# A change to a kernel

A Trainium2 kernel in raw Bass. Each change is traced through the code before it is run; then its result is given, and at the end why.

## The inputs

From the reference program:

~~~python
kernel_name = 'mk_decoder_postln_d1_seqx_r4_4f0264'
~~~

The reference program's inputs, by name, type and shape:

~~~text
x: float32 [1, 2048, 256]
ctx_1024: float32 [1, 1601, 256]
L0_attn_rotation_params: float32 [16, 16]
L0_attn_entangle_params: float32 [16, 16]
L0_xattn_Wq: float32 [256, 256]
L0_xattn_bq: float32 [256]
L0_xattn_Wk: float32 [256, 256]
L0_xattn_bk: float32 [256]
L0_xattn_Wv: float32 [256, 256]
L0_xattn_bv: float32 [256]
L0_xattn_Wo: float32 [256, 256]
L0_xattn_bo: float32 [256]
L0_ffn_weight_q: int8 [256, 256]
L0_ffn_weight_scale: float32 [256]
L0_ffn_bias: float32 [256]
~~~

## The kernel

This version passes the check below. Parts that the changes do not touch are left out, as marked.

~~~python
from contextlib import ExitStack
import math
import numpy as np
import concourse.bass as bass
from concourse import mybir
P = 128
F32 = mybir.dt.float32
BF16 = mybir.dt.bfloat16
I32 = mybir.dt.int32
ALU = mybir.AluOpType
ACT = mybir.ActivationFunctionType
AX = mybir.AxisListType
L, D, H, DH = 2048, 256, 16, 16
NT = L // P
LC = 1601
NCT = (LC + P - 1) // P
CT = D // P
ROWS = 6 * DH
KROWS = ROWS + 3
RING = 4
LOOPS = 3
UNITS = 16
AHEAD = 20
CHUNK = 512
NF = 9
EPS = 1e-5
TOPK = int(2 * math.log(L))
NEG = -3.0e38
ROUND = 1.5 * 2.0 ** 23
C1, S1, R2 = math.cos(math.pi / 8), math.sin(math.pi / 8), math.sqrt(0.5)
K_PARTS = [(0, 3, 0), (48, 2, 0), (80, 1, 0)]
Q_PARTS = [(0, 1, 0), (16, 1, 0), (32, 1, 0), (48, 1, 1), (64, 1, 1), (80, 1, 2)]
LOADS = len(K_PARTS) + len(Q_PARTS)
def tables():
    f1 = np.arange(NF)
    a, b = np.arange(P), np.arange(P)
    ang = 2 * np.pi * ((a[:, None, None] * (f1[None, :, None] + 16 * b[None, None, :])) % L) / L
    c, s = np.cos(ang), np.sin(ang)
    t1 = np.stack([c, s, -s], axis=2)
    t2 = np.stack([c.transpose(2, 1, 0), s.transpose(2, 1, 0)], axis=2)
    wt = np.where((f1 == 0) | (f1 == 8), 1.0, 2.0)
    ang16 = 2 * np.pi * ((f1[:, None] * np.arange(16)[None, :]) % 16) / 16
    w16 = np.stack([np.cos(ang16), -np.sin(ang16)], 1) * wt[:, None, None] / (L * D)
    e16 = np.stack([np.cos(ang16), np.sin(ang16)], 1) * wt[:, None, None] / L
    sgn = np.where(a < 64, 1.0, -1.0)
    sel = np.zeros((P, 68))
# ... lines 47 to 56 left out
def decoder_layer(nc, A, out):
    ctx = ExitStack()
    base = (nc.sbuf_base + 31) // 32 * 32
    KB = 1024
    names = [0]
    def sb(off, shape, dt=F32):
        names[0] += 1
        return nc.alloc_sbuf_tensor_at(f"t{names[0]}", shape, dt, offset=base + off)
    O_X, O_Y, O_KV, O_KQ = 0, 16 * KB, 32 * KB, 64 * KB
    O_SP, O_P, O_OSB, O_V = 88 * KB, 120 * KB, 136 * KB, 140 * KB
    O_T1, O_T2, O_FR, O_S = 146 * KB, 160 * KB, 170 * KB, 186 * KB
    class Region:
        def __init__(self, at, end):
            self.at, self.end = at, end
        def __call__(self, shape, dt=F32):
            size = int(np.prod(shape[1:])) * {F32: 4, BF16: 2, I32: 4}[dt]
            t = sb(self.at, shape, dt)
            self.at += (size + 31) // 32 * 32
            assert base + self.at <= base + self.end, (self.at, self.end)
            return t
# ... lines 77 to 88 left out
    o_ring = [O_KQ, O_KQ + 8 * KB, O_KQ + 16 * KB, O_Y]
    k_ring = [sb(o, [P, L], BF16) for o in o_ring]
    q_ring = [sb(o + 4 * KB, [P, L], BF16) for o in o_ring]
    probs = [sb(O_P + 2 * KB * n, [P, CHUNK]) for n in range(8)]
    o_sb = [sb(O_OSB + 2 * KB * n, [P, CHUNK]) for n in range(2)]
    v_ring = [sb(O_Y + 8 * KB + 2 * KB * b, [P, NT, 32]) for b in range(RING)]
    kv = sb(O_KV, [P, NT, 2 * D])
# ... lines 96 to 117 left out
    ones_row = small([1, P])
    mx, negm, mrest = small([P, 2, NT, 2]), small([P, NT]), small([P, NT])
    msplit, mT, recip = small([P, 8, NT], BF16), small([3 * NT, P], BF16), small([P, 2, 4, 4])
    csum, gvec, bb, extra = small([P, CT]), small([P, CT]), small([1, 1]), small([1, 1])
# ... lines 122 to 136 left out
    TILE_OF = [0, 8] + [t for n in range(1, 8) for t in (n, 16 - n)]
    GROUPS = 4
# ... lines 139 to 144 left out
    ps = ctx.enter_context(nc.psum_tensor("ps", [P, 8, CHUNK], F32))
    mx_ps = [ps[:, 0:2, :], ps[:, 2:4, :]]
    def ex_bank(c, wide):
        return ps[:, c - 2 if wide and c >= 2 else 4 + c % 2, :]
    o_ps = [ps[:, 6 + n, :] for n in range(2)]
    out_t = [ps[:, 6 + n, 0:NT * 17].rearrange("p (s c d) -> p s c d", s=4, d=17) for n in range(2)]
    mt_ps = [ps[:, 6 + n, 384:448].bitcast(BF16) for n in range(2)]
    ks = nc.dram_tensor("k_parts", [3, D, L], BF16, kind="Internal").ap()
    qs = nc.dram_tensor("q_parts", [3, D, L], BF16, kind="Internal").ap()
    sems = {}
    def S(name):
        if name not in sems:
            sems[name] = ctx.enter_context(nc.semaphore(name))
        return sems[name]
    HALF = L // 2
    PIECES = [(0, 0, slice(0, HALF)), (1, 0, slice(0, HALF)), (0, 0, slice(HALF, L)), (1, 0, slice(HALF, L)),
              (0, 1, slice(0, L)), (1, 1, slice(0, L))]
    CTX_BANKS = (4, 5, 7)
    kq_loaded = [S(f"kq_loaded{b}") for b in range(RING)]
    m_rows = [S(f"m_rows{b}") for b in range(RING)]
    parts_out = [S(f"parts_out{c}") for c in range(CT)]
    SLOT_R = {0: 0, 8: 1, 4: 2, 2: 4, 6: 5, 1: 8, 7: 9, 3: 10, 5: 11}
    SLOT_I = {4: 3, 2: 6, 6: 7, 1: 12, 7: 13, 3: 14, 5: 15}
    X_ORDER = [0, 8, 4, 1, 7, 3, 5, 2, 6]
    F_ORDER = [0, 8, 4, 2, 6, 1, 7, 3, 5]
    slot = [zs_a[:, n, :] for n in range(14)] + [zs_b[:, n, :] for n in range(16)]
    F1, F2, G1, G3, SA1, SA2, SB1, SB2 = slot[22:30]
    O = {4: c_big[:, 4, :], 1: y1[:, 4, :], 2: y1[:, 5, :], 3: y1[:, 6, :], 5: y1[:, 7, :], 6: y1[:, 8, :], 7: y1[:, 9, :]}
    SD = c_big[:, 5, :]
    block = ctx.enter_context(nc.Block())
    def load(sp, b, h):
        for r, n, m in K_PARTS:
            sp.dma_start(k_ring[b][r:r + DH * n, :], ks[m:m + n, bass.ds(h * DH, DH), :]).then_inc(kq_loaded[b], 16)
        for r, n, m in Q_PARTS:
            sp.dma_start(q_ring[b][r:r + DH * n, :], qs[m:m + n, bass.ds(h * DH, DH), :]).then_inc(kq_loaded[b], 16)
    def rows(sp, b, h):
        sp.wait_ge(S("mT_copied"), h + 1)
        sp.dma_start(q_ring[b][ROWS:KROWS, :].rearrange("p (t i) -> p t i", i=P), mT[:, :]).then_inc(m_rows[b], 16)
    @block.sync
    def _(sp):
# ... lines 185 to 191 left out
        for m in range(3):
            if m < 2:
                sp.wait_ge(S(f"part{m + 1}_ready"), 4)
            else:
                sp.wait_ge(S("part3_k"), 2)
            for r, n, first in K_PARTS:
                if first <= m < first + n:
                    sp.dma_start(k_ring[0][r + DH * m:r + DH * m + DH, :], parts[3 + m][0:DH, 0, :])\
                      .then_inc(S("first_loaded"), 16)
            if m == 2:
                sp.wait_ge(S("part3_q"), 2)
            for r, _, part in Q_PARTS:
                if part == m:
                    sp.dma_start(q_ring[0][r:r + DH, :], parts[m][0:DH, 0, :]).then_inc(S("first_loaded"), 16)
        def send_parts(c):
            for n in range(6):
                dst = ks if n >= 3 else qs
                sp.dma_start(dst[n % 3, c * P:(c + 1) * P, :], parts[n][:, c, :]).then_inc(parts_out[c], 16)
        send_parts(0)
# ... lines 211 to 229 left out
        sp.dma_start(tab_inv[:, :, :, :], A["tab_inv"]).then_inc(S("tabs_in"), 16)
        def step(it, hb, more_rows, more_loads):
            h = it * RING + hb
            if more_rows:
                rows(sp, (hb + 1) % RING, h + 1)
            if more_loads:
                sp.wait_ge(S("quads_done"), (h + 1) * UNITS + 2)
                load(sp, hb % RING, h + RING)
        with sp.Fori(0, LOOPS) as it:
            for hb in range(RING):
                step(it, hb, True, True)
        for hb in range(H - LOOPS * RING):
            h = LOOPS * RING + hb
            step(LOOPS, hb, h + 1 < H, h + RING < H)
        sp.wait_ge(S("corr_tiles"), 1)
        sp.dma_start(c_row[0:1, :].rearrange("p (t i) -> p t i", i=P), c_tiles[:, :]).then_inc(S("corr_sb"), 16)
# ... lines 246 to 249 left out
        for k in range(GROUPS):
# ... lines 251 to 254 left out
            while tiles:
                n = 2 if len(tiles) > 1 and tiles[1] == tiles[0] + 1 else 1
                r = slice(tiles[0], tiles[0] + n)
                sp.dma_start(o_v[:, r, :], x3[:, r, :]).then_inc(S("stored"), 16)
# ... lines 259 to 261 left out
    def _(pe):
        pe.sem_inc(S("quads_done"), 2)
        pe.wait_ge(S("weights_in"), 16)
        pe.wait_ge(S("cols_in"), 16)
        for e in range(CT):
            for half, (wl, wr) in enumerate(((wkT, wqT), (wvT, wo))):
                for c in range(CT):
                    pe.matmul(ps[:, e, half * D:(half + 1) * D], wl[:, c, e * P:(e + 1) * P], wr[:, c, :],
                              start=(c == 0), stop=(c == CT - 1))
        for half, (bl, wr) in enumerate(((bkc, wqT), (bvc, wo))):
            for c in range(CT):
                pe.matmul(ps[0:1, 2, half * D:(half + 1) * D], bl[:, c:c + 1], wr[:, c, :],
                          start=(c == 0), stop=(c == CT - 1))
        for e in range(CT):
            for c in range(CT):
                pe.matmul(ps[:, 3, e:e + 1], wkT[:, c, e * P:(e + 1) * P], bqc[:, c:c + 1],
                          start=(c == 0), stop=(c == CT - 1))
        for c in range(CT):
            last = pe.matmul(ps[0:1, 3, 4:5], bkc[:, c:c + 1], bqc[:, c:c + 1], start=(c == 0), stop=(c == CT - 1))
        last.then_inc(S("fold_ps"), 1)
        pe.wait_ge(S("ones_set"), 1)
        pe.wait_ge(S("fold_sb"), 3)
        pe.matmul(ps[:, 6, :], ones_row[0:1, :], bias_row[0:1, :], start=True, stop=True).then_inc(S("fold_ps"), 1)
        def context(n):
            t, half, c = n // 4, n // 2 % 2, n % 2
            if n == 0:
                pe.wait_ge(S("ctx_in"), 16)
            if n % 4 == 0 and t >= 3:
                pe.wait_ge(S("kv_sb"), t - 2)
            m = min(P, LC - t * P)
            last = pe.matmul(ps[0:m, CTX_BANKS[t % 3], half * D:(half + 1) * D], ctxT[:, c, t * P:t * P + m],
                             ab[:, c, half * D:(half + 1) * D], start=(c == 0), stop=(c == CT - 1))
            if n % 4 == 3:
                last.then_inc(S("kv_ps"), 1)
        def maxima(b, half, tile, use, n):
            if n == 0:
                pe.wait_ge(S("mx_free"), use + 1)
            k0 = half * 1024 + n * CHUNK
            ins = pe.matmul(mx_ps[half][:, n, :], q_ring[b][0:ROWS, tile * P:(tile + 1) * P],
                            k_ring[b][0:ROWS, k0:k0 + CHUNK], start=True, stop=True)
            if n == 1:
                ins.then_inc(S("mx_ready"), 1)
        def turn_maxima(h, bank):
            pe.wait_ge(S("split_ready"), h + 1)
            pe.transpose(mt_ps[bank], msplit[:, :, :].rearrange("p m t -> p (m t)"), identb[:, :])\
              .then_inc(S("mT_ready"), 1)
        def exponents(b, c, j, e, wide):
            if not wide or (j == 0 and c < 2):
                pe.wait_ge(S("probs_ready"), e + 1)
            elif j == 0:
                pe.wait_ge(S("mx_free"), 2 * H * UNITS + 2)
            else:
                pe.wait_ge(S("probs_ready"), e - 1)
            pe.matmul(ex_bank(c, wide), k_ring[b][0:KROWS, j * P:(j + 1) * P],
                      q_ring[b][0:KROWS, c * CHUNK:(c + 1) * CHUNK], start=True, stop=True).then_inc(S("scores_ready"), 1)
        def values(it, n):
            hb, j = n // UNITS, n % UNITS
            if j == 0:
                pe.wait_ge(S("mT_copied"), it * RING + hb + 1)
            pe.wait_ge(S("probs_ready"), (it * (RING * UNITS) + n) * 4 + 6)
            for c in range(4):
                last = pe.matmul(o_ps[hb % 2][32 * c:32 * c + 32, :], v_ring[hb % RING][:, j, :],
                                 probs[4 * (n % 2) + c][:, :], start=(j == 0), stop=(j == UNITS - 1))
            last.then_inc(S("quads_done"), 1)
        def turn_out(h, bank):
            pe.wait_ge(S("o_copied"), h + 1)
            for s in range(4):
                last = pe.matmul(out_t[bank][:, s, :, :], o_sb[bank][:, s * P:(s + 1) * P], sel[:, :],
                                 start=True, stop=True)
            last.then_inc(S("outt_ready"), 1)
        done = 0
        for use in range(2 * AHEAD):
            g, half = use // 2, use % 2
            if use == 0:
                pe.wait_ge(S("first_loaded"), 16 * 12)
                pe.wait_ge(S("fold_sb"), 5)
            if g == UNITS and half == 0:
                pe.wait_ge(kq_loaded[1], 16 * LOADS)
            maxima(g // UNITS, half, g % UNITS, use, 0)
            if use + 1 < 2 * AHEAD:
                maxima(g // UNITS, half, g % UNITS, use, 1)
            while done < 4 * NCT and done * (2 * UNITS) < (use + 1) * 4 * NCT:
                context(done)
                done += 1
            if use == 2 * UNITS + 1:
                pe.wait_ge(S("consts_in"), 32)
                pe.wait_ge(S("fold_sb"), 6)
                turn_maxima(0, 0)
        pe.wait_ge(S("kv_sb"), NCT)
        pe.wait_ge(S("v_set"), RING)
        pe.wait_ge(S("k_ones"), RING)
        def scores(it, n, c, wide=False):
            hb, j = n // UNITS, n % UNITS
            if j == 0 and c == 0:
                pe.wait_ge(m_rows[hb % RING], (it + hb // RING) * 16 + 16)
            exponents(hb % RING, c, j, it * (RING * UNITS * 4) + 4 * n + c, wide)
        def heads(it, count, last):
            for n in range(count * UNITS):
                hb, j = n // UNITS, n % UNITS
                h = it * RING + hb
                g = n + AHEAD
                more = not last or n + 1 < count * UNITS
                wide = last and n + 1 >= (count - 1) * UNITS
                ahead = not last or g < count * UNITS
                mb, tile, use = g // UNITS % RING, g % UNITS, (it * (RING * UNITS) + g) * 2
                if more:
                    scores(it, n + 1, 0, wide)
                if not last or g - 1 < count * UNITS:
                    maxima((g - 1) // UNITS % RING, 1, (g - 1) % UNITS, use - 1, 1)
                if more:
                    for c in range(1, 4 if wide else 2):
                        scores(it, n + 1, c, wide)
                if j == 0:
                    pe.wait_ge(S("v_ready"), h + 1)
                if j == 13 and (not last or hb + 1 < count):
                    pe.wait_ge(S("attn_ready"), h)
                    turn_maxima(h + 1, (hb + 1) % 2)
                values(it, n)
                if more and not wide:
                    scores(it, n + 1, 2)
                if ahead:
                    if tile == 0:
                        nth = it + g // UNITS // RING + (1 if mb else 0)
                        pe.wait_ge(kq_loaded[mb], nth * (16 * LOADS))
                    maxima(mb, 0, tile, use, 0)
                if more and not wide:
                    scores(it, n + 1, 3)
                if ahead:
                    maxima(mb, 0, tile, use, 1)
                    maxima(mb, 1, tile, use + 1, 0)
                if j == UNITS - 1:
                    turn_out(h, hb % 2)
        for c in range(4):
            scores(0, 0, c)
        with pe.Fori(0, LOOPS) as it:
            heads(it, RING, False)
        heads(LOOPS, H - LOOPS * RING, True)
        def forward(src, cols, f, re, im):
            yr = src[:, SLOT_R[f], cols]
            odd = f not in (0, 8)
            pe.matmul(re, tab_fwd[:, f, 0, :], yr, start=True, stop=not odd)
            if odd:
                pe.matmul(re, tab_fwd[:, f, 2, :], src[:, SLOT_I[f], cols], start=False, stop=True)
            last = pe.matmul(im, tab_fwd[:, f, 1, :], yr, start=True, stop=not odd)
            if odd:
                last = pe.matmul(im, tab_fwd[:, f, 0, :], src[:, SLOT_I[f], cols], start=False, stop=True)
            return last
        pe.wait_ge(S("tabs_in"), 32)
        pe.wait_ge(S("kvy_ready"), 1)
        pe.wait_ge(S("mx_free"), 2 * H * UNITS + 2)
        pe.wait_ge(S("csum_ready"), CT)
        for c in range(CT):
            last = pe.matmul(ps[0:1, 3, 0:1], csum[:, c:c + 1], gvec[:, c:c + 1], start=(c == 0), stop=(c == CT - 1))
        last.then_inc(S("fold_ps"), 1)
        for n, f in enumerate(X_ORDER):
            if n == 3:
                pe.wait_ge(S("fold_sb"), 7)
            if n >= 4:
                pe.wait_ge(S("kf_sb"), n - 3)
            forward(kvy, slice(0, D), f, ps[:, n % 4, 0:D], ps[:, n % 4, D:2 * D]).then_inc(S("kf_ps"), 1)
        pe.wait_ge(S("probs_ready"), H * 64 + 2)
        pe.wait_ge(S("attn_ready"), H)
        for n, f in enumerate(X_ORDER):
            if f == 0:
                pe.wait_ge(S("y1_even"), 1)
            elif f == 1:
                pe.wait_ge(S("y1_odd"), 1)
            elif f == 2:
                pe.wait_ge(S("y1_two"), 1)
            if n >= 4:
# ... lines 432 to 435 left out
        o = ps[:, 0, 0:18].rearrange("p (f m) -> p f m", m=2)
        pe.matmul(o, tab_inv[:, 0, 0, :], rj[:, :, 0:2], start=True, stop=False)
        pe.matmul(o, tab_inv[:, 0, 1, :], rj[:, :, 2:4], start=False, stop=True).then_inc(S("u_ps"), 1)
        pe.wait_ge(S("u_sb"), 1)
        pe.transpose(ps[0:18, 1, 0:P], u_sb[:, :], ident[:, :]).then_inc(S("u_ps"), 1)
        pe.wait_ge(S("u_sb"), 2)
        pe.matmul(ps[0:16, 2, 0:P], w16[:, :], uT[:, :], start=True, stop=True).then_inc(S("corr_ps"), 1)
        for n, f in enumerate(F_ORDER):
            b = 3 + n % 4
# ... lines 445 to 447 left out
        pe.wait_ge(S("wrec_ready"), 1)
        pe.matmul(ps[:, 7, 0:1], ones_row[0:1, :], wrec[0:1, :], start=True, stop=True).then_inc(S("wrec_ps"), 1)
        pe.wait_ge(S("w_turned"), 16)
        pe.matmul(ps[:, 0, 0:18], w_tiles[:, :], e16[:, :], start=True, stop=True).then_inc(S("h_ps"), 1)
        pe.wait_ge(S("h_sb"), 4)
        o = ps[:, 1, 0:18].rearrange("p (f m) -> p f m", m=2)
        pe.matmul(o, tab_fwd[:, 0, 0, :], hh[:, :, 0:2], start=True, stop=False)
        pe.matmul(o, tab_fwd[:, 0, 1, :], hh[:, :, 2:4], start=False, stop=True).then_inc(S("h_ps"), 1)
        pe.wait_ge(S("vf_sb"), 2 * NF)
        for n, f in enumerate(F_ORDER):
            pe.wait_ge(S("g_ready"), 2 * (n + 1))
            if n >= 6:
                pe.wait_ge(S("z_sb"), n - 5)
            w = D if f in (0, 8) else 2 * D
            o = ps[:, 2 + n % 6, 0:w]
            if f in (0, 8):
                pe.matmul(o, gtab[:, f, 0, :], spec[:, f, 2, :], start=True, stop=False)
                last = pe.matmul(o, gtab[:, f, 1, :], spec[:, f, 3, :], start=False, stop=True)
            else:
                pe.matmul(o, gtab[:, f, 0, :], spec[:, f, 2:4, :].rearrange("p a c -> p (a c)"), start=True, stop=False)
                last = pe.matmul(o, gtab[:, f, 1, :], spec[:, f, 3:5, :].rearrange("p a c -> p (a c)"),
                                 start=False, stop=True)
            last.then_inc(S("z_ps"), 1)
        pe.wait_ge(S("wffn_ready"), 1)
# ... lines 472 to 490 left out
    def _(act):
# ... lines 492 to 494 left out
        def part(m, n):
            kq, c, r = PIECES[n]
            if m == 0:
                act.wait_ge(S("full_ready"), n + 1)
            elif n < 4:
                act.wait_ge(S("rest_ready"), n + 1)
            else:
                act.wait_ge(S("rest_late"), n - 3)
            act.activation(parts[3 * kq + m][:, c, r], full[kq][:, r], ACT.Copy).then_inc(S(f"part{m + 1}_ready"), 1)
# ... lines 504 to 516 left out
        for t in range(NCT):
# ... lines 518 to 524 left out
                        act.wait_ge(S("csum_ready"), c)
                    act.activation(sum_junk[:, :], ctxT[:, c, :], ACT.Copy, accum_out=csum[:, c:c + 1])\
                       .then_inc(S("csum_ready"), 1)
            n = min(P, LC - t * P)
            act.wait_ge(S("kv_ps"), t + 1)
            if t == NCT - 1:
                act.wait_ge(S("kv_zero"), 1)
            act.activation(kv[0:n, t, :], ps[0:n, CTX_BANKS[t % 3], :], ACT.Copy).then_inc(S("kv_sb"), 1)
        def copy_turned(h, bank, sent):
            act.wait_ge(S("mT_ready"), h + 1)
            if sent:
                act.wait_ge(*sent)
            act.activation(mT[:, :], mt_ps[bank][0:3 * NT, :], ACT.Copy).then_inc(S("mT_copied"), 1)
        copy_turned(0, 0, None)
        act.wait_ge(parts_out[1], 96)
        def exps(it, n, r, wide=False):
            e = it * (RING * UNITS * 4) + 4 * n + r
            if r == 0:
                act.wait_ge(S("quads_done"), it * (RING * UNITS) + n + 1)
            act.wait_ge(S("scores_ready"), e + 1)
            act.activation(probs[4 * (n % 2) + r][:, :], ex_bank(r, wide), ACT.Exp).then_inc(S("probs_ready"), 1)
        def copy_out(h, bank):
            act.wait_ge(S("quads_done"), (h + 1) * UNITS + 2)
            act.activation(o_sb[bank][:, :], o_ps[bank], ACT.Copy).then_inc(S("o_copied"), 1)
        def heads(it, count, last):
            for n in range(count * UNITS):
                hb, j = n // UNITS, n % UNITS
                h = it * RING + hb
                more = not last or n + 1 < count * UNITS
                wide = last and n + 1 >= (count - 1) * UNITS
                if more:
                    exps(it, n + 1, 0, wide)
                if j == 13 and (not last or hb + 1 < count):
                    copy_turned(h + 1, (hb + 1) % 2, (m_rows[hb % RING], (it + hb // RING) * 16 + 16))
                if more:
                    exps(it, n + 1, 1, wide)
                if j == UNITS - 1:
                    copy_out(h, hb % 2)
                if more:
                    exps(it, n + 1, 2, wide)
                    exps(it, n + 1, 3, wide)
        for r in range(4):
            exps(0, 0, r)
        with act.Fori(0, LOOPS) as it:
            heads(it, RING, False)
        heads(LOOPS, H - LOOPS * RING, True)
        act.wait_ge(S("fold_ps"), 3)
        act.activation(extra[0:1, :], ps[0:1, 3, 0:1], ACT.Copy).then_inc(S("fold_sb"), 1)
        for n, f in enumerate(X_ORDER):
            act.wait_ge(S("kf_ps"), n + 1)
            act.activation(spec[:, f, 0:2, :], ps[:, n % 4, :].rearrange("p (a c) -> p a c", a=2), ACT.Copy)\
               .then_inc(S("kf_sb"), 1)
            if 1 <= n <= 4:
                g = n - 1
                act.wait_ge(S("nbias_ready"), g + 1)
                for t in (8 + 2 * g, 9 + 2 * g):
                    act.activation(x1[:, t, :], y_sb[:, t, :], ACT.Identity, bias=nbias[:, t:t + 1],
                                   scale=rstd[:, t:t + 1]).then_inc(S("x1_act"), 1)
        act.wait_ge(S("u_ps"), 2)
        act.activation(uT[:, :], ps[0:18, 1, 0:P], ACT.Copy).then_inc(S("u_sb"), 1)
        act.wait_ge(S("corr_ps"), 1)
        act.activation(c_tiles[:, :], ps[0:16, 2, 0:P], ACT.Copy).then_inc(S("corr_tiles"), 1)
        for n, f in enumerate(F_ORDER):
            act.wait_ge(S("vf_ps"), n + 1)
            b = 3 + n % 4
            act.activation(spec[:, f, 2:4, :], ps[:, b, :].rearrange("p (a c) -> p a c", a=2), ACT.Copy)\
               .then_inc(S("vf_sb"), 1)
            act.activation(spec[:, f, 4, :], ps[:, b, 0:D], ACT.Copy, scale=-1.0).then_inc(S("vf_sb"), 1)
            if n == 3:
                act.wait_ge(S("nmax_ready"), 1)
                act.wait_ge(S("corr_sb"), 16)
                act.activation(e_row[0:1, :], c_row[0:1, :], ACT.Exp, bias=nmax[0:1, :]).then_inc(S("e_ready"), 1)
        act.wait_ge(S("hf_sb"), 2)
        for n, f in enumerate(F_ORDER):
# ... lines 599 to 602 left out
        def norm2(k):
            act.wait_ge(S("nbias2_ready"), k + 1)
            for n in range(4 * k, 4 * k + 4):
                act.activation(x2[:, n, :], x2[:, n, :], ACT.Identity, bias=nbias[:, n:n + 1],
                               scale=rstd[:, n:n + 1]).then_inc(S("x2_ready"), 1)
# ... lines 608 to 627 left out
    def _(pool):
        chain = [0]
        def link(ins):
            chain[0] += 1
            ins.then_inc(S("pool_chain"), 1)
            pool.wait_ge(S("pool_chain"), chain[0])
        def tt(o, a, b, op):
            return pool.tensor_tensor(o, a, b, op)
        def scaled(o, a, by):
            return pool.tensor_scalar(o, a, by, None, ALU.mult)
        pool.memset(ones_row[:, :], 1.0).then_inc(S("ones_set"), 1)
        pool.memset(kv[:, NCT - 1:NT, :], 0.0).then_inc(S("kv_zero"), 1)
# ... lines 640 to 643 left out
        pool.wait_ge(S("part3_q"), 2)
        link(pool.memset(k_ring[2][ROWS:KROWS, :], 1.0))
        pool.sem_inc(S("k_ones"), 1)
        pool.wait_ge(S("full_ready"), 6)
# ... lines 648 to 661 left out
        def take_values(h):
            if h >= RING:
                pool.wait_ge(S("quads_done"), (h - RING + 1) * UNITS + 2)
            pool.tensor_copy(v_ring[h % RING][:, :, 0:DH], x_sb[:, :, h * DH:(h + 1) * DH]).then_inc(S("v_ready"), 1)
        def residual(h):
            pool.wait_ge(S("attn_ready"), h + 1)
            tt(y_sb[:, :, h * DH:(h + 1) * DH], attn[h % RING][:, :, :], x_sb[:, :, h * DH:(h + 1) * DH], ALU.add)\
                .then_inc(S("attn_used"), 1)
        def even_side(x, y, s):
            link(tt(s[:, 0:4, :], y[:, 0:4, :], y[:, 4:8, :], ALU.add))
            link(tt(s[:, 4:8, :], y[:, 0:4, :], y[:, 4:8, :], ALU.subtract))
            link(tt(s[:, 8:10, :], s[:, 0:2, :], s[:, 2:4, :], ALU.add))
            link(tt(y[:, 2:4, :], s[:, 0:2, :], s[:, 2:4, :], ALU.subtract))
            link(tt(y[:, 0, :], s[:, 8, :], s[:, 9, :], ALU.add))
            link(tt(y[:, 1, :], s[:, 8, :], s[:, 9, :], ALU.subtract))
            link(tt(s[:, 8, :], s[:, 5, :], s[:, 7, :], ALU.subtract))
            link(tt(s[:, 9, :], s[:, 5, :], s[:, 7, :], ALU.add))
        def kv_dft():
# ... lines 680 to 699 left out
            for side, b0, p in ((0, 14, 0), (1, 15, 3)):
                link(scaled(s[:, 6, :], s[:, p + 1, :], R2))
                link(tt(s[:, 7, :], s[:, b0, :], s[:, 6, :], ALU.add))
                if side == 0:
                    link(tt(s[:, 8, :], s[:, b0, :], s[:, 6, :], ALU.subtract))
                else:
                    link(tt(s[:, 8, :], s[:, 6, :], s[:, b0, :], ALU.subtract))
                ca, cb = (C1, S1) if side == 0 else (S1, C1)
                link(scaled(s[:, 9, :], s[:, p, :], ca))
                link(scaled(s[:, 10, :], s[:, p + 2, :], cb))
# ... lines 710 to 716 left out
                if side == 0:
                    link(tt(y[:, o + 1, :], s[:, 7, :], s[:, 9, :], ALU.subtract))
                    link(tt(y[:, o + 3, :], s[:, 8, :], s[:, 10, :], ALU.subtract))
                else:
                    link(tt(y[:, o + 1, :], s[:, 9, :], s[:, 7, :], ALU.subtract))
                    link(tt(y[:, o + 3, :], s[:, 10, :], s[:, 8, :], ALU.subtract))
# ... lines 723 to 726 left out
        pool.wait_ge(S("v_ready"), RING)
        link(pool.memset(k_ring[3][ROWS:KROWS, :], 1.0))
        pool.sem_inc(S("k_ones"), 1)
        pool.wait_ge(S("kv_sb"), NCT)
        for t in range(NCT):
            n = min(P, LC - t * P)
            ins = tt(kv[0:n, t, :], kv[0:n, t, :], bias_b[0:n, :], ALU.add)
        link(ins)
        pool.sem_inc(S("attn_used"), RING)
        work = kv_dft()
        for h in range(H):
            next(work, None)
            residual(h)
            if h + RING < H:
# ... lines 741 to 743 left out
        def inverse_roots(lo, n, which, name):
            pool.wait_ge(S(name), which)
            link(pool.tensor_scalar(rstd[:, lo:lo + n], mv[:, lo:lo + n, 1], EPS, None, ALU.add))
            tt(rstd[:, lo:lo + n], rstd[:, lo:lo + n], expo[:, lo:lo + n], ALU.pow).then_inc(S(name + "_root"), 1)
        pairs = lambda a: a.rearrange("p (s t) -> p s t", s=2)
        for g in range(4):
            r = pairs(rstd[:, :])[:, :, 2 * g:2 * g + 2]
            pool.wait_ge(S("var1"), g + 1)
            v = mv[:, :, 1:2].rearrange("p (s t) m -> p s (t m)", s=2)[:, :, 2 * g:2 * g + 2]
            link(pool.tensor_scalar(r, v, EPS, None, ALU.add))
            tt(r, r, pairs(expo[:, :])[:, :, 2 * g:2 * g + 2], ALU.pow).then_inc(S("var1_root"), 1)
        pool.wait_ge(S("y1_sum"), 4)
# ... lines 756 to 768 left out
        Z = lambda f: z[:, f, 1, :]
# ... lines 770 to 784 left out
        def inverse_roots(k, name):
            g = slice(4 * k, 4 * k + 4)
            pool.wait_ge(S(name), k + 1)
            link(pool.tensor_scalar(rstd[:, g], mv[:, g, 1], EPS, None, ALU.add))
            tt(rstd[:, g], rstd[:, g], expo[:, g], ALU.pow).then_inc(S(name + "_root"), 1)
        inverse_roots(0, "var2")
        inverse_roots(1, "var2")
        def with_bias(k):
            g = slice(4 * k, 4 * k + 4)
            pool.wait_ge(S("x2_ready"), 4 * k + 4)
            tt(x2b[:, g, :], x2[:, g, :], fb_b[:, :].unsqueeze(1).broadcast_to([P, 4, D]), ALU.add)\
                .then_inc(S("x2b_ready"), 1)
        def add_x2(k):
            g = slice(4 * k, 4 * k + 4)
            pool.wait_ge(S("x2b_ready"), k + 1)
            pool.wait_ge(S("y3_made"), 4 * k + 4)
            tt(y3[:, g, :], y3[:, g, :], x2b[:, g, :], ALU.add).then_inc(S("y3_ready"), 1)
# ... lines 802 to 812 left out
    def _(dve):
        chain = [0]
        def link(ins):
            chain[0] += 1
            ins.then_inc(S("dve_chain"), 1)
            dve.wait_ge(S("dve_chain"), chain[0])
        dve.sem_inc(S("mx_free"), 2)
        dve.memset(msplit[:, 3:8, :], 0.0)
        for b in range(2):
            dve.memset(k_ring[b][ROWS:KROWS, :], 1.0).then_inc(S("k_ones"), 1)
        dve.wait_ge(S("cols_in"), 16)
        def full_piece(n):
            kq, c, r = PIECES[n]
            if kq:
                ins = dve.tensor_scalar(full[1][:, r], xT[:, c, r], entc[:, c:c + 1], None, ALU.mult)
            else:
                dve.wait_ge(S(f"xT_in{n // 2}"), 16)
                ins = dve.tensor_scalar(full[0][:, r], xT[:, c, r], rotc[:, c:c + 1], float(DH) ** -0.5, ALU.mult, ALU.mult)
            ins.then_inc(S("full_ready"), 1)
        for n in range(4):
            full_piece(n)
        for n in range(4):
            kq, _, r = PIECES[n]
            dve.wait_ge(S("part1_ready"), n + 1)
            dve.wait_ge(S("full_ready"), n + 1)
            dve.tensor_tensor(full[kq][:, r], full[kq][:, r], parts[3 * kq][:, 0, r], ALU.subtract)\
               .then_inc(S("rest_ready"), 1)
        for n in (1, 3):
            r = PIECES[n][2]
            dve.wait_ge(S("part2_ready"), n + 1)
            dve.wait_ge(S("rest_ready"), n + 1)
            dve.tensor_tensor(parts[5][:, 0, r], full[1][:, r], parts[4][:, 0, r], ALU.subtract).then_inc(S("part3_k"), 1)
        def reduce_max(half, g, use):
            dve.wait_ge(S("mx_ready"), use + 1)
            dve.tensor_reduce(mx[:, g // UNITS % 2, g % UNITS, half:half + 1], mx_ps[half], AX.XY, ALU.max).then_inc(S("mx_free"), 1)
        def split(h, parity, step, first=False):
            def then(ins, n):
                ins.then_inc(S("split_chain"), 1)
                dve.wait_ge(S("split_chain"), h * 4 + n)
            if step == 0:
                dve.wait_ge(S("mx_free"), (h + 1) * (2 * UNITS) + 2)
                dve.tensor_reduce(negm[:, :], mx[:, parity, :, :], AX.X, ALU.max, negate=True).then_inc(S("split_chain"), 1)
            elif step == 1:
                if not first:
                    dve.wait_ge(S("mT_ready"), h)
                dve.wait_ge(S("split_chain"), h * 4 + 1)
                then(dve.tensor_copy(msplit[:, 0, :], negm[:, :]), 2)
                dve.tensor_tensor(mrest[:, :], negm[:, :], msplit[:, 0, :], ALU.subtract).then_inc(S("split_chain"), 1)
            else:
                dve.wait_ge(S("split_chain"), h * 4 + 3)
                then(dve.tensor_copy(msplit[:, 1, :], mrest[:, :]), 4)
                dve.tensor_tensor(msplit[:, 2, :], mrest[:, :], msplit[:, 1, :], ALU.subtract)\
                   .then_inc(S("split_ready"), 1)
        def normalise(b, h, bank):
            dve.wait_ge(S("outt_ready"), h + 1)
            dve.reciprocal(recip[:, bank, :, :], out_t[bank][:, :, :, 16]).then_inc(S("recip_ready"), 1)
            dve.wait_ge(S("recip_ready"), h + 1)
            dve.wait_ge(S("attn_used"), h + 1)
            dve.tensor_tensor(attn[b][:, :, :].rearrange("p (c s) d -> p s c d", s=4), out_t[bank][:, :, :, 0:DH],
                              recip[:, bank, :, :].unsqueeze(3).broadcast_to([P, 4, 4, DH]), ALU.mult)\
               .then_inc(S("attn_ready"), 1)
        for g in range(AHEAD):
            if g == 3:
                dve.wait_ge(S("part3_k"), 2)
                dve.wait_ge(S("part3_q"), 2)
                full_piece(4)
                full_piece(5)
            for half in range(2):
                reduce_max(half, g, 2 * g + half)
                if g == UNITS:
                    split(0, 0, half + 1, True)
            if g == UNITS - 1:
                split(0, 0, 0)
        def heads(it, count, last):
            for n in range(count * UNITS):
                g = n + AHEAD
                h_max = it * RING + g // UNITS
                for half in range(2):
                    if not last or g < count * UNITS:
                        reduce_max(half, g, (it * (RING * UNITS) + g) * 2 + half)
                    if g % UNITS == 0 and (not last or g <= count * UNITS):
                        split(h_max - 1, None, half + 1)
                if g % UNITS == UNITS - 1 and (not last or g < count * UNITS):
                    split(h_max, g // UNITS % 2, 0)
                if n % UNITS == UNITS - 1:
                    hb = n // UNITS
                    normalise(hb % RING, it * RING + hb, hb % 2)
        with dve.Fori(0, LOOPS) as it:
            heads(it, RING, False)
        heads(LOOPS, H - LOOPS * RING, True)
        def moments(src, tiles, name):
            for t in tiles:
                last = dve.bn_stats(stats[:, t, :], src[:, t, :])
            link(last)
            for t in tiles:
                last = dve.bn_aggr(mv[:, t, :], stats[:, t, :])
            last.then_inc(S(name), 1)
        def norm(dst, src, t):
            return dve.tensor_scalar(dst[:, t, :], src[:, t, :], mv[:, t, 0:1], rstd[:, t:t + 1],
                                     ALU.subtract, ALU.mult)
        dve.wait_ge(S("attn_used"), H + RING)
        y, s = y1, scr1
        def ln1_moments(g):
            moments(y_sb, (2 * g, 2 * g + 1, 2 * g + 8, 2 * g + 9), "var1")
        def ln1_norm(g):
            dve.wait_ge(S("var1_root"), g + 1)
            dve.wait_ge(S("var1"), g + 1)
            r = slice(8 + 2 * g, 10 + 2 * g)
            dve.scalar_tensor_tensor(nbias[:, r], mv[:, r, 0], -1.0, rstd[:, r], ALU.mult, ALU.mult)\
               .then_inc(S("nbias_ready"), 1)
            norm(x1, y_sb, 2 * g)
            link(norm(x1, y_sb, 2 * g + 1))
        def ln1_sums(g):
            dve.wait_ge(S("x1_act"), 2 * g + 2)
            a, b = slice(2 * g, 2 * g + 2), slice(8 + 2 * g, 10 + 2 * g)
            dve.tensor_tensor(y[:, a, :], x1[:, a, :], x1[:, b, :], ALU.add).then_inc(S("y1_sum"), 1)
            dve.tensor_tensor(y[:, b, :], x1[:, a, :], x1[:, b, :], ALU.subtract).then_inc(S("y1_diff"), 1)
# ... lines 930 to 948 left out
        def stt(o, a, by, b, op):
            return dve.scalar_tensor_tensor(o, a, by, b, ALU.mult, op)
# ... lines 951 to 953 left out
        for side in range(2):
            b0, p = y[:, 8 + 4 * side, :], 10 + 3 * side
            ca, cb = (C1, S1) if side == 0 else (S1, C1)
            stt(v0, s[:, p + 1, :], R2, b0, ALU.add)
            if side == 0:
                stt(v1, s[:, p + 1, :], -R2, b0, ALU.add)
            else:
                stt(v1, s[:, p + 1, :], R2, b0, ALU.subtract)
            dve.tensor_scalar(g0, s[:, p + 2, :], cb, None, ALU.mult)
            link(dve.tensor_scalar(g1, s[:, p + 2, :], ca, None, ALU.mult))
            stt(v2, s[:, p, :], ca, g0, ALU.add)
            link(stt(v3, s[:, p, :], cb, g1, ALU.subtract))
# ... lines 966 to 970 left out
            if side == 0:
                dve.tensor_tensor(y[:, o + 1, :], v0, v2, ALU.subtract)
                last = dve.tensor_tensor(y[:, o + 3, :], v1, v3, ALU.subtract)
            else:
                dve.tensor_tensor(y[:, o + 1, :], v2, v0, ALU.subtract)
                last = dve.tensor_tensor(y[:, o + 3, :], v3, v1, ALU.subtract)
# ... lines 977 to 1002 left out
        dve.tensor_copy(rj[:, :, 0], ri[:, :, 0]).then_inc(S("rj_ready"), 1)
        dve.tensor_scalar(rj[:, :, 1], ri[:, :, 1], sign[:, 1:2], None, ALU.mult).then_inc(S("rj_ready"), 1)
        dve.tensor_scalar(rj[:, :, 2], ri[:, :, 1], sign[:, 0:1], None, ALU.mult).then_inc(S("rj_ready"), 1)
        dve.tensor_copy(rj[:, :, 3], ri[:, :, 0]).then_inc(S("rj_ready"), 1)
        dve.tensor_copy(wffn[:, :, :], wffn_words[:, :, 0:2 * D:2]).then_inc(S("wffn_ready"), 1)
# ... lines 1008 to 1015 left out
        dve.wait_ge(S("corr_sb"), 16)
        link(dve.max(top[:, 0:8], c_row[:, :]))
        dve.tensor_scalar(nmax[:, :], top[:, 0:1], -1.0, None, ALU.mult).then_inc(S("nmax_ready"), 1)
        link(dve.match_replace(c2_row[:, :], top[:, 0:8], c_row[:, :], NEG))
        link(dve.max(top[:, 8:16], c2_row[:, :]))
        link(dve.memset(top[:, TOPK:16], NEG))
        link(dve.match_replace(w_row[:, :], top[:, 8:16], c2_row[:, :], NEG))
# ... lines 1023 to 1039 left out
        dve.tensor_copy(hf[:, :, 0:2], hp2).then_inc(S("hf_sb"), 1)
        dve.tensor_scalar(hf[:, :, 2], hp2[:, :, 1], -1.0, None, ALU.mult).then_inc(S("hf_sb"), 1)
        dve.wait_ge(S("hf_sb"), 2)
        for n, f in enumerate(F_ORDER):
# ... lines 1044 to 1046 left out
        def take(n):
            f = F_ORDER[n]
            dve.wait_ge(S("z_ps"), n + 1)
            r, i = SLOT_R[f], SLOT_I.get(f)
            o = ps[:, 2 + n % 6, :]
            if i is None:
                ins = stt(z[:, f, 0, :], y1[:, r, :], 1.0 / 16, o[:, 0:D], ALU.add)
            else:
                ins = stt(z[:, f, :, :], y1[:, r:i + 1:i - r, :], 1.0 / 8, o.rearrange("p (a c) -> p a c", a=2), ALU.add)
            ins.then_inc(S("z_sb"), 1)
        C = lambda f: z[:, f, 0, :]
        tt = lambda o, a, b, op: dve.tensor_tensor(o, a, b, op)
        E = slot[0:9]
# ... lines 1060 to 1090 left out
        tt(V1, P1, Q1, ALU.add)
        dve.tensor_scalar(V2, Q2, S1, None, ALU.mult)
        link(dve.tensor_scalar(V3, Q2, C1, None, ALU.mult))
        stt(A1, P2, C1, V2, ALU.add)
        stt(A2, P2, S1, V3, ALU.subtract)
# ... lines 1096 to 1104 left out
        W1, W2, H1, H3 = (y1[:, n, :] for n in range(4))
        dve.tensor_scalar(W1, SB1, C1, None, ALU.mult)
        dve.tensor_scalar(W2, SB1, S1, None, ALU.mult)
        stt(O[2], SD, R2, F2, ALU.add)
        link(stt(O[6], SD, R2, F2, ALU.subtract))
# ... lines 1110 to 1115 left out
        def group_out(k):
            for n in range(2 * k, 2 * k + 2):
                if n == 0:
                    dve.tensor_copy(x2[:, 0, :], E[0])
                    last = dve.tensor_copy(x2[:, 1, :], E[8])
                else:
                    tt(x2[:, 2 * n, :], E[n], O[n], ALU.add)
                    last = tt(x2[:, 2 * n + 1, :], E[n], O[n], ALU.subtract)
            link(last)
            moments(x2, range(4 * k, 4 * k + 4), "var2")
        def negated_mean(k, name, done):
            g = slice(4 * k, 4 * k + 4)
            dve.wait_ge(S(name), k + 1)
            dve.wait_ge(S(name + "_root"), k + 1)
            dve.scalar_tensor_tensor(nbias[:, g], mv[:, g, 0], -1.0, rstd[:, g], ALU.mult, ALU.mult)\
               .then_inc(S(done), 1)
        group_out(0)
        group_out(1)
        def scale_out(k):
            dve.wait_ge(S("ffn_ps"), k + 1)
            for n in range(4):
                t = 4 * k + n
                dve.scalar_tensor_tensor(y3[:, t, :], ps[:, 4 + 2 * (k % 2) + n // 2, n % 2 * D:(n % 2 + 1) * D],
                                         xscale[:, t:t + 1], ws_b[:, :], ALU.mult, ALU.mult)\
                   .then_inc(S("y3_made"), 1)
        def moments3(k):
            dve.wait_ge(S("y3_ready"), k + 1)
            moments(y3, range(4 * k, 4 * k + 4), "var3")
        negated_mean(0, "var2", "nbias2_ready")
        for k in range(GROUPS):
# ... lines 1146 to 1148 left out
            dve.wait_ge(S("x2_ready"), 4 * k + 4)
            link(dve.tensor_reduce(amax[:, g], x2[:, g, :], AX.X, ALU.max, apply_absolute_value=True))
            link(dve.tensor_scalar(xscale[:, g], amax[:, g], 1e-6, 1.0 / 127.0, ALU.max, ALU.mult))
            dve.reciprocal(xinv[:, g], xscale[:, g]).then_inc(S("xinv_ready"), 1)
            if k >= 2:
# ... lines 1154 to 1159 left out
            if k:
                dve.wait_ge(S("xqb_ready"), k)
            dve.tensor_scalar(xqc[:, :, :], xq[:, :, :], ROUND - 128.0, ROUND + 127.0, ALU.max, ALU.min)\
               .then_inc(S("xqc_ready"), 1)
        scale_out(2)
# ... lines 1165 to 1178 left out
def kernel(**inputs):
# ... lines 1180 to 1182 left out
    def cols(v):
        return np.ascontiguousarray(v.reshape(CT, P).T)
    def rows_of(v):
        return np.ascontiguousarray(np.broadcast_to(v[None, :], (P, v.shape[0])))
    arrays = {
        "x": a["x"][0], "xT": a["x"][0].T, "ctxT": a["ctx_1024"][0].T,
# ... lines 1189 to 1197 left out
    handles = {k: nc.dram_tensor(k, v.shape, mybir.dt.from_np(v.dtype), kind="ExternalInput").ap()
               for k, v in arrays.items()}
    result = nc.dram_tensor("layer_out", [L, D], F32, kind="ExternalOutput").ap()
# ... lines 1201 to 1204 left out
~~~

## The check

Each version is built for the chip and then run in the instruction-level simulator with its race detector on. The run must end, and the outputs must be finite and agree with the reference within bounds. A version can fail by a data race, a semaphore race, a deadlock, NaN or inf, wrong values, a read of memory that it has not written, or a refusal by the build. The simulator fills memory that was never written with NaN and refuses most reads of bytes that still belong to an earlier tile.

## Change 1, to the kernel above

~~~diff
--- before.py
+++ after.py
@@ -293,14 +293,13 @@
                              ab[:, c, half * D:(half + 1) * D], start=(c == 0), stop=(c == CT - 1))
             if n % 4 == 3:
                 last.then_inc(S("kv_ps"), 1)
-        def maxima(b, half, tile, use, n):
-            if n == 0:
-                pe.wait_ge(S("mx_free"), use + 1)
-            k0 = half * 1024 + n * CHUNK
-            ins = pe.matmul(mx_ps[half][:, n, :], q_ring[b][0:ROWS, tile * P:(tile + 1) * P],
-                            k_ring[b][0:ROWS, k0:k0 + CHUNK], start=True, stop=True)
-            if n == 1:
-                ins.then_inc(S("mx_ready"), 1)
+        def maxima(b, half, tile, use):
+            pe.wait_ge(S("mx_free"), use + 1)
+            for n in range(2):
+                k0 = half * 1024 + n * CHUNK
+                last = pe.matmul(mx_ps[half][:, n, :], q_ring[b][0:ROWS, tile * P:(tile + 1) * P],
+                                 k_ring[b][0:ROWS, k0:k0 + CHUNK], start=True, stop=True)
+            last.then_inc(S("mx_ready"), 1)
         def turn_maxima(h, bank):
             pe.wait_ge(S("split_ready"), h + 1)
             pe.transpose(mt_ps[bank], msplit[:, :, :].rearrange("p m t -> p (m t)"), identb[:, :])\
@@ -337,9 +336,7 @@
                 pe.wait_ge(S("fold_sb"), 5)
             if g == UNITS and half == 0:
                 pe.wait_ge(kq_loaded[1], 16 * LOADS)
-            maxima(g // UNITS, half, g % UNITS, use, 0)
-            if use + 1 < 2 * AHEAD:
-                maxima(g // UNITS, half, g % UNITS, use, 1)
+            maxima(g // UNITS, half, g % UNITS, use)
             while done < 4 * NCT and done * (2 * UNITS) < (use + 1) * 4 * NCT:
                 context(done)
                 done += 1
@@ -362,33 +359,25 @@
                 g = n + AHEAD
                 more = not last or n + 1 < count * UNITS
                 wide = last and n + 1 >= (count - 1) * UNITS
-                ahead = not last or g < count * UNITS
-                mb, tile, use = g // UNITS % RING, g % UNITS, (it * (RING * UNITS) + g) * 2
                 if more:
-                    scores(it, n + 1, 0, wide)
-                if not last or g - 1 < count * UNITS:
-                    maxima((g - 1) // UNITS % RING, 1, (g - 1) % UNITS, use - 1, 1)
-                if more:
-                    for c in range(1, 4 if wide else 2):
+                    for c in range(4 if wide else 2):
                         scores(it, n + 1, c, wide)
                 if j == 0:
                     pe.wait_ge(S("v_ready"), h + 1)
+                values(it, n)
+                if more and not wide:
+                    scores(it, n + 1, 2)
+                    scores(it, n + 1, 3)
                 if j == 13 and (not last or hb + 1 < count):
                     pe.wait_ge(S("attn_ready"), h)
                     turn_maxima(h + 1, (hb + 1) % 2)
-                values(it, n)
-                if more and not wide:
-                    scores(it, n + 1, 2)
-                if ahead:
+                if not last or g < count * UNITS:
+                    mb, tile, use = g // UNITS % RING, g % UNITS, (it * (RING * UNITS) + g) * 2
                     if tile == 0:
                         nth = it + g // UNITS // RING + (1 if mb else 0)
                         pe.wait_ge(kq_loaded[mb], nth * (16 * LOADS))
-                    maxima(mb, 0, tile, use, 0)
-                if more and not wide:
-                    scores(it, n + 1, 3)
-                if ahead:
-                    maxima(mb, 0, tile, use, 1)
-                    maxima(mb, 1, tile, use + 1, 0)
+                    maxima(mb, 0, tile, use)
+                    maxima(mb, 1, tile, use + 1)
                 if j == UNITS - 1:
                     turn_out(h, hb % 2)
         for c in range(4):
@@ -851,11 +840,9 @@
                 dve.wait_ge(S("split_chain"), h * 4 + n)
             if step == 0:
                 dve.wait_ge(S("mx_free"), (h + 1) * (2 * UNITS) + 2)
-                dve.tensor_reduce(negm[:, :], mx[:, parity, :, :], AX.X, ALU.max, negate=True).then_inc(S("split_chain"), 1)
-            elif step == 1:
+                then(dve.tensor_reduce(negm[:, :], mx[:, parity, :, :], AX.X, ALU.max, negate=True), 1)
                 if not first:
                     dve.wait_ge(S("mT_ready"), h)
-                dve.wait_ge(S("split_chain"), h * 4 + 1)
                 then(dve.tensor_copy(msplit[:, 0, :], negm[:, :]), 2)
                 dve.tensor_tensor(mrest[:, :], negm[:, :], msplit[:, 0, :], ALU.subtract).then_inc(S("split_chain"), 1)
             else:
@@ -879,10 +866,10 @@
                 full_piece(5)
             for half in range(2):
                 reduce_max(half, g, 2 * g + half)
-                if g == UNITS:
-                    split(0, 0, half + 1, True)
+                if g == UNITS and half == 0:
+                    split(0, 0, 1, True)
             if g == UNITS - 1:
-                split(0, 0, 0)
+                split(0, 0, 0, True)
         def heads(it, count, last):
             for n in range(count * UNITS):
                 g = n + AHEAD
@@ -890,8 +877,8 @@
                 for half in range(2):
                     if not last or g < count * UNITS:
                         reduce_max(half, g, (it * (RING * UNITS) + g) * 2 + half)
-                    if g % UNITS == 0 and (not last or g <= count * UNITS):
-                        split(h_max - 1, None, half + 1)
+                    if half == 0 and g % UNITS == 0 and (not last or g <= count * UNITS):
+                        split(h_max - 1, None, 1)
                 if g % UNITS == UNITS - 1 and (not last or g < count * UNITS):
                     split(h_max, g // UNITS % 2, 0)
                 if n % UNITS == UNITS - 1:
~~~

### Trace

1. The hunks in order.
- `maxima`: parameter `n` is dropped. One call waits `mx_free`, writes both banks of `mx_ps[half]` (banks 0-1 or 2-3) and increments `mx_ready`.
- PE prologue: 40 whole `maxima` calls. The second half of use 39 is no longer postponed.
- PE `heads`: the carried-over half `maxima` is gone. `values(it, n)` follows scores 0 and 1, then come scores 2 and 3, then `turn_maxima` at j == 13, then both `maxima`.
- DVE `split`: steps 0 and 1 merge. `negm`, `msplit[:, 0, :]` and `mrest` are made together, and the `mT_ready` wait moves with them. The `else` branch is now reached with step 1.
- DVE prologue and `heads`: the last part of `split` runs after half 0 of g % 16 == 0. `split(0, 0, 0, True)` now passes `first`.
- The ACT code is untouched.

2. `maxima` counts. `dve.sem_inc(S("mx_free"), 2)` seeds 2. Use 0 waits 1, use 1 waits 2, and use 2 waits 3, which is the reduction of use 0 from the same banks. Use 39 waits 40, the reduction of use 37. In `heads`, n = 0 gives g = 20 and uses 40 and 41, the next two numbers. The last tile of the final pass is g = 63, and `g < count * UNITS` guards it on both engines. `mx_ready` rises once per use, after the second matmul. The Trainium skill (TensorE page) states that matmuls complete in program order, so that increment covers both banks. This place closes.

3. Does the merged `split` keep its counts? For h = 0 in the prologue at g = 15, it waits `mx_free` >= 34, which is 2 + 32 reductions. The reduction brings `split_chain` to 1 and is waited, the copy brings 2 and is waited, and the subtraction brings 3. At g = 16 after half 0, 3 is waited, the copy gives 4, and the last subtraction gives `split_ready` 1. Each head still adds four. `negm` is overwritten for the next head only after its readers passed the wait for 3. `mrest` is rewritten after `mT_ready` >= h, which follows the transpose that waited on `split_ready`. The counts close.

4. Can the earlier `dve.wait_ge(S("mT_ready"), h)` block? Head 1's step 0 comes at n = 11, where g = 31, and needs `mT_ready` >= 1. That is `turn_maxima(0, 0)`, issued in the prologue at use 33. It needs `split_ready` 1, which DVE supplies after reducing use 32. PE has already issued use 32 by then. No cycle forms here.

Head 1's second part comes at n = 12 (g = 32) after half 0 of use 64, which PE issues in its own trip 12. `split_ready` can therefore be 2 before PE trip 13. DVE is not the obstacle.

5. The moved transpose shares bank 6 or 7 with `o_ps` and `out_t`. It writes columns of bank 6 + (hb + 1) % 2, and `pe.wait_ge(S("attn_ready"), h)` still stands in front of it, so head h - 1's output has been read. `values` of head h + 1 waits `mT_copied` >= h + 2 before reusing the bank. The memory ordering is intact.

6. Does the new PE position agree with ACT's order? First the seed of `probs_ready` is needed. Its initial increment is in a left-out line. ACT adds H * 64 in total, while PE finally waits `H * 64 + 2`, so at least 2 is seeded. `values` waits 4n + 6 for its four probabilities, which number 4n + 4, so a correct wait needs a seed of 2. Hence exp index e done means a count of e + 3.

7. PE, first pass, it = 0, n = 13, j = 13, h = 0, not wide. The order is now:
- scores(14, 0): e = 56, waits 57, which is exp 54 = (13, 2).
- scores(14, 1): e = 57, waits 58, which is exp 55 = (13, 3).
- values(13): waits 4 * 13 + 6 = 58, the same count.
- scores(14, 2): e = 58, waits 59, which is exp 56 = (14, 0).
- scores(14, 3): e = 59, waits 60, which is exp 57 = (14, 1).
- only then `turn_maxima(1, 1)`, which increments `mT_ready` to 2.

8. ACT in the same trip runs `exps(it, n + 1, 0, wide)`, then `copy_turned(h + 1, ...)`, then `exps(it, n + 1, 1, wide)`. Exp (14, 0) waits `quads_done` >= 15, met by the seed 2 plus values 0..12, and `scores_ready` >= 57. It runs and the count is 59. Next `copy_turned(1, 1, ...)` executes `act.wait_ge(S("mT_ready"), h + 1)` with its h = 1, so it waits for 2. Only the prologue transpose has run, so `mT_ready` is 1.

9. Can anything else release either side? `mT_ready` is incremented only in `turn_maxima`. The one giving 2 lies behind scores(14, 3) on PE. That matmul waits `probs_ready` >= 60, and exp (14, 1) lies behind `copy_turned` on ACT. `heads` on ACT has no other exponent before it. Each side waits on the other: PE at 60 with the count at 59, ACT at 2 with the count at 1. Waits on a queue are taken in order; the PE reorder described by the Trainium skill (TensorE page) pulls only weight loads ahead, never this transpose past a blocked matmul.

In the old order the transpose stood before `values` and before scores 2 and 3, after waits for only 57 and 58. That broke the loop.

10. Do trips 0..12 fail earlier? For them j != 13, so ACT has no `copy_turned`. Scores 2 and 3 wait on exps 0 and 1 of the same n + 1, whose scores were already issued. The slot load at g = 32 waits `kq_loaded[2]` at one full load. Its issuing lines are partly left out, but nothing in the diff touches them. The preceding trips run.

11. The stop in steps 7 to 9 does not depend on timing and comes in head 0. The bank, `mx` and `split` changes hold on the printed lines. The forecast is a deadlock between PE's scores(14, 3) and ACT's `copy_turned(1, 1)` at unit 13 of the first head.

Verdict before the run: it deadlocks (chance of passing: 2 in 100).

### Result

The version deadlocked.

~~~text
DeadlockException: Deadlock detected!
simulate(): machine quiescent with 11 timeline(s) still parked — deadlock:
  Core 0: PE waits for ACT, ACT waits for PE.
  The program has branches, so an instruction said to be still to come may never run.
  Core 0: PE is stuck at I-1218 (Matmult, kernel.py:314): probs_ready (Sem148) is 59 and must be >= 60. ACT I-4733 (Activation, kernel.py:534) adds 1 on each pass of its loop, and ACT is stuck in that loop at I-8977; 507 more instructions would add to it.
  Core 0: ACT is stuck at I-8977 (FusedRegOps, just before kernel.py:526): mT_ready (Sem145) is 1 and must be >= 2. PE I-1223 (Matmult, kernel.py:305) would add 1, but comes 2 instructions after I-1218, where PE is stuck; 6 more instructions would add to it.
  Core 0: PL is stuck at I-6799 (TensorTensor, kernel.py:624): attn_ready (Sem151) is 0 and must be >= 1. DVE I-7421 (TensorTensor, kernel.py:858) would add 1, but comes 13 instructions after I-7388, where DVE is stuck; 7 more instruc
~~~

## Trying a fix

Steps 6 to 9 already found this fault. PE I-1218 is `scores(14, 3)`, with `probs_ready` 59 below 60; ACT I-8977 is `copy_turned(1, 1)`, with `mT_ready` 1 below 2. PE I-1223, the moved transpose, comes behind I-1218. It must precede `scores(it, n + 1, 3)` again.

~~~diff
--- before.py
+++ after.py
@@ -366,10 +366,10 @@
                     pe.wait_ge(S("v_ready"), h + 1)
                 values(it, n)
+                if j == 13 and (not last or hb + 1 < count):
+                    pe.wait_ge(S("attn_ready"), h)
+                    turn_maxima(h + 1, (hb + 1) % 2)
                 if more and not wide:
                     scores(it, n + 1, 2)
                     scores(it, n + 1, 3)
-                if j == 13 and (not last or hb + 1 < count):
-                    pe.wait_ge(S("attn_ready"), h)
-                    turn_maxima(h + 1, (hb + 1) % 2)
                 if not last or g < count * UNITS:
                     mb, tile, use = g // UNITS % RING, g % UNITS, (it * (RING * UNITS) + g) * 2
~~~

Before the transpose PE now needs `probs_ready` 58 only, which ACT reaches before `copy_turned`. The transpose also needs `split_ready` 2, which follows from use 64, issued in trip 12, and `attn_ready` h, from the previous head. No count or bank changes. In the last pass the transposes stay in trips that are not wide. The remaining risk is a race that the early stop hid in the merged `split` or the whole `maxima`; the printed counts show none. Chance of passing: 93 in 100.

The patched version passed the check.

The run confirms that the patch cures the cycle; the patched version was not run on a chip. It did not test the merged `split` alone. "It must precede" holds only while ACT's order stands: moving `copy_turned` behind `exps(it, n + 1, 1, wide)` would also open the cycle. The patch gives up issuing scores 2 and 3 before the transpose. Score 2 could have stayed in front, since it needs exp 0 alone.

## Why change 1 failed

The deciding rule comes from the code: each queue passes its waits in order, and each increment lies behind the other queue's wait. Before the change, the transpose stood ahead of `scores(it, n + 1, 3)`, which needs an exponent from behind `copy_turned`. The Trainium skill's PE reordering (TensorE page) only pulls weight loads ahead, so a chip would hang too (not run).

The trace in hindsight. The forecast was right; steps 7 to 9 decided it.

Step 6 rested on a left-out line for the `probs_ready` seed and inferred 2 from the waits; the reported 59 after 57 exps, indices 0 to 56, confirms it. Step 10's `kq_loaded` loads rested partly on left-out lines; the stop at unit 13 shows they did not block first. The merged `split` and the whole `maxima` calls drew no complaint before the stop; the moved transpose was not reached. The patched version, which keeps both and the transpose after `values`, passed the check.

To carry over. When a producing instruction moves past other waits on one in-order queue, list what the consumer's queue holds behind its wait for that producer, and check that none of it is needed, directly or through another queue, by the instructions now standing before the producer.
